# Sharing one Newton inverse-root chain between the two layer norms, and whole-chunk pooling, in the steps that run before the expert tiles

A Trainium2 kernel in raw Bass, reviewed for correctness before it was run.

## The reference

~~~python
import numpy as np
import jax
import jax.numpy as jnp
def _softmax(x, axis=-1):
    return jax.nn.softmax(x, axis=axis)
def _gelu(x):
    return jax.nn.gelu(x, approximate=True)
def _silu(x):
    return jax.nn.silu(x)
def _sigmoid(x):
    return jax.nn.sigmoid(x)
def _layernorm(x, axis=-1, eps=1e-05):
    m = jnp.mean(x, axis=axis, keepdims=True)
    v = jnp.var(x, axis=axis, keepdims=True)
    return (x - m) / jnp.sqrt(v + eps)
def _scatter_add(tgt, idx, src, axis=0):
    return tgt.at[idx].add(src)
def _segment_sum(src, seg, n):
    return jax.ops.segment_sum(src, seg, n)
kernel_name = 'mk_vit_tower_d1_tok_img768_r4_7cfedf'
def setup_inputs(seed: int=0):
    np.random.seed(seed)
    _w = jnp.asarray
    def _rec_inputs():
        import jax
        import jax.numpy as jnp
        _rk = jax.random.key(seed)
        x = -0.000147625 + 0.999875 * jax.random.normal(jax.random.fold_in(_rk, 1), (64, 12, 224, 224), jnp.float32)
        return x
    x = _rec_inputs()
    def _L0_tok_setup():
        import jax, jax.numpy as jnp
        import numpy as np
        IMG = 224
        PATCH = 16
        EMBED = 192
        C = 12
        B = 64
        key = jax.random.key(seed)
        k1, k2 = jax.random.split(key)
        x = jax.random.normal(k1, (B, C, IMG, IMG), dtype=jnp.float32)
        channel_weights = jax.random.normal(k2, (C, EMBED), dtype=jnp.float32)
        return {'x': x, 'channel_weights': channel_weights}
    _L0_tok_all = _L0_tok_setup()
    _L0_tok_in = {k: v for k, v in _L0_tok_all.items() if k in ('channel_weights',)}
    del _L0_tok_all
    def _L0_attn_setup():
        import jax, jax.numpy as jnp
        import numpy as np
        import math
        DIM = 192
        NUM_HEADS = 12
        HEAD_DIM = DIM // NUM_HEADS
        ORDER = 2
        SCALE = HEAD_DIM ** (-0.5)
        key = jax.random.key(seed)
        ks = jax.random.split(key, 5)
        B, N, C = (8, 256, DIM)
        x = jax.random.normal(ks[0], (B, N, C), dtype=jnp.float32)
        w_qkv = jax.random.normal(ks[1], (C, 3 * C), dtype=jnp.float32) * C ** (-0.5)
        w_proj = jax.random.normal(ks[2], (C, C), dtype=jnp.float32) * C ** (-0.5)
        b_proj = jax.random.normal(ks[3], (C,), dtype=jnp.float32) * 0.02
        return {'x': x, 'w_qkv': w_qkv, 'w_proj': w_proj, 'b_proj': b_proj}
    _L0_attn_all = _L0_attn_setup()
    _L0_attn_in = {k: v for k, v in _L0_attn_all.items() if k in ('w_qkv', 'w_proj', 'b_proj')}
    del _L0_attn_all
    def _L0_ffn_setup():
        import jax, jax.numpy as jnp
        import numpy as np
        E, C, F, K = (8, 192, 768, 2)
        key = jax.random.key(seed)
        k0, k1, k2, k3 = jax.random.split(key, 4)
        B, T = (8, 512)
        return {'x': jax.random.normal(k0, (B, T, C), jnp.float32), 'router_w': jax.random.normal(k1, (E, C), jnp.float32) * 0.02, 'w1': jax.random.normal(k2, (E, C, F), jnp.float32) * 0.02, 'b1': jnp.zeros((E, F), jnp.float32), 'w2': jax.random.normal(k3, (E, F, C), jnp.float32) * 0.02, 'b2': jnp.zeros((E, C), jnp.float32)}
    _L0_ffn_all = _L0_ffn_setup()
    _L0_ffn_in = {k: v for k, v in _L0_ffn_all.items() if k in ('router_w', 'w1', 'b1', 'w2', 'b2')}
    del _L0_ffn_all
    return {'x': x, 'L0_tok_channel_weights': _L0_tok_in['channel_weights'], 'L0_attn_w_qkv': _L0_attn_in['w_qkv'], 'L0_attn_w_proj': _L0_attn_in['w_proj'], 'L0_attn_b_proj': _L0_attn_in['b_proj'], 'L0_ffn_router_w': _L0_ffn_in['router_w'], 'L0_ffn_w1': _L0_ffn_in['w1'], 'L0_ffn_b1': _L0_ffn_in['b1'], 'L0_ffn_w2': _L0_ffn_in['w2'], 'L0_ffn_b2': _L0_ffn_in['b2']}
def reference(x, L0_tok_channel_weights, L0_attn_w_qkv, L0_attn_w_proj, L0_attn_b_proj, L0_ffn_router_w, L0_ffn_w1, L0_ffn_b1, L0_ffn_w2, L0_ffn_b2):
    import jax
    import jax.numpy as jnp
    def _L0_tok_ref(x, channel_weights):
        import jax, jax.numpy as jnp
        import numpy as np
        IMG = 224
        PATCH = 16
        EMBED = 192
        C = 12
        B = 64
        Bb, Cc, H, W = x.shape
        K = PATCH
        n = H // K
        pooled = x.reshape(Bb, Cc, n, K, n, K).sum(axis=(3, 5))
        out = jnp.einsum('bcij,ce->bije', pooled, channel_weights)
        return out.reshape(Bb, n * n, EMBED)
    def _L0_attn_ref(x, w_qkv, w_proj, b_proj):
        import jax, jax.numpy as jnp
        import numpy as np
        import math
        DIM = 192
        NUM_HEADS = 12
        HEAD_DIM = DIM // NUM_HEADS
        ORDER = 2
        SCALE = HEAD_DIM ** (-0.5)
        B, N, C = x.shape
        H, Dh = (NUM_HEADS, HEAD_DIM)
        qkv = (x @ w_qkv).reshape(B, N, 3, H, Dh)
        qkv = jnp.transpose(qkv, (2, 0, 3, 1, 4))
        q, k, v = (qkv[0], qkv[1], qkv[2])
        q = q * SCALE
        qk = jnp.einsum('bhnd,bhmd->bhnm', q, k)
        attn = jnp.ones_like(qk)
        x_power = qk
        for i in range(1, ORDER + 1):
            attn = attn + x_power / math.factorial(i)
            if i < ORDER:
                x_power = x_power * qk
        attn = jax.nn.relu(attn)
        attn = attn / jnp.sum(attn, axis=-1, keepdims=True)
        out = jnp.einsum('bhnm,bhmd->bhnd', attn, v)
        out = jnp.transpose(out, (0, 2, 1, 3)).reshape(B, N, C)
        return out @ w_proj + b_proj
    def _L0_ffn_ref(x, router_w, w1, b1, w2, b2):
        import jax, jax.numpy as jnp
        import numpy as np
        E, C, F, K = (8, 192, 768, 2)
        B, T, Cc = x.shape
        flat = x.reshape(-1, Cc)
        logits = flat @ router_w.T
        probs = jax.nn.softmax(logits.astype(jnp.float32), axis=-1)
        top_w, top_i = jax.lax.top_k(probs, K)
        top_w = (top_w / top_w.sum(-1, keepdims=True)).astype(x.dtype)
        out = jnp.zeros_like(flat)
        for e in range(E):
            w_e = jnp.sum(top_w * (top_i == e), axis=-1)[:, None]
            h = jax.nn.gelu(flat @ w1[e] + b1[e], approximate=False)
            out = out + w_e * (h @ w2[e] + b2[e])
        return out.reshape(B, T, Cc)
    h = _L0_tok_ref(x, L0_tok_channel_weights)
    h = h + _L0_attn_ref(_layernorm(h, axis=-1), L0_attn_w_qkv, L0_attn_w_proj, L0_attn_b_proj)
    h = h + _L0_ffn_ref(_layernorm(h, axis=-1), L0_ffn_router_w, L0_ffn_w1, L0_ffn_b1, L0_ffn_w2, L0_ffn_b2)
    return h
_drawn_inputs = setup_inputs
def setup_inputs(seed=0):
    import zlib
    import numpy as np
    out = dict(_drawn_inputs(seed))
    spreads = {'L0_ffn_b1': (0.0, 0.8), 'L0_ffn_b2': (0.0, 2.0)}
    factors = {'L0_attn_w_qkv': 8.0,
     'L0_attn_w_proj': 8.0,
     'L0_attn_b_proj': 172.344,
     'L0_ffn_router_w': 8.0,
     'L0_ffn_w1': 8.0,
     'L0_ffn_w2': 8.0}
    for name, (base, spread) in spreads.items():
        noise = np.random.default_rng([zlib.crc32(name.encode()), seed]).standard_normal(out[name].shape)
        drawn = base * np.exp(spread * noise) if base else spread * noise
        out[name] = jnp.asarray(drawn.astype(out[name].dtype))
    for name, factor in factors.items():
        out[name] = (out[name] * factor).astype(out[name].dtype)
    return out
~~~

## The kernel before

This version passed the check below.

Parts that the change does not touch are left out, as marked.

~~~python
from contextlib import ExitStack
import numpy as np
import concourse.bass as bass
from concourse import mybir
ALU = mybir.AluOpType
ACT = mybir.ActivationFunctionType
F32 = mybir.dt.float32
F32R = mybir.dt.float32r
BF16 = mybir.dt.bfloat16
I32 = mybir.dt.int32
U32 = mybir.dt.uint32
AX = mybir.AxisListType
B, C, IMG, PATCH = 64, 12, 224, 16
G = IMG // PATCH
NTOK = G * G
E = 192
HEADS, HD = 12, 16
NE, FF = 8, 768
EPS = 1e-5
IPS = 4
STEPS = B // IPS
TOK = NTOK // 2
NT = 2 * IPS
RP = 112
RT = IPS * NTOK // RP
assert RT * RP == IPS * NTOK
EIGHTH = PATCH * PATCH // 8
GROUPS = IPS * C // 16
NSUM = GROUPS * NTOK
U = C + 1
NF = U * (U + 1) // 2
FOFF = [sum(U - a for a in range(i)) for i in range(U)]
HV = HD + 1
NV = HEADS * HV
ATT = E + U
KA = (ATT + 1) // 2
KB = ATT - KA
RES = E + NE
ROW = E + NE + 1
T = 512
TP = T // 128
MC = FF // 128
KH = E // 2
KB1 = E - 128
HF = FF // 2
FB = 5
TOKENS = B * NTOK
CAP = TOKENS + 4 * T
IDLE = NE * CAP
CHUNKS = 14
XSLOTS = 7
HALVES = 2
SUMS = NSUM // (CHUNKS * HALVES)
TILES_PER_STEP = 3
PRO = 4
WIDE = 4
MIDDLE = (STEPS - PRO + WIDE) * TILES_PER_STEP
SURE = (STEPS - PRO + 2) * TILES_PER_STEP
TU = TP // 2
TAIL = 3
TILES = MIDDLE + TAIL * TILES_PER_STEP
# ... lines 62 to 71 left out
_C = {}
_W = 0
# ... lines 74 to 79 left out
CONSTS = _W
def constants():
# ... lines 82 to 88 left out
    put("spread", np.tile(np.eye(C), (1, IPS)), C)
# ... lines 90 to 107 left out
    put("iota", np.tile(np.arange(NE), (128, 1)), 128)
    put("base", np.tile(np.arange(NE) * CAP, (128, 1)), 128)
# ... lines 110 to 113 left out
STEP_ALONE = """S3 P P P P P P P P P P P P P P P P S4 S5 P P S6.0 S6.1 P S6.2 P S6.3 S7.0 P P S7.1 P P S8.0 P S8.1 P S8.2 P P S8.3
    T1 S10 T2 R V.0 V.1 S11 V.2 V.3 S9 Q0 Q1 Q2 Q3""".split()
ORDER = [
# ... lines 117 to 123 left out
LAST = """S3 P P P P P P P P P P S4 S5 P P P G0 G4 S6.0 S6.1 S6.2 S6.3 S7.0 P S7.1 P P G5 G1 P S8.0 S8.1 S8.2 S8.3 S10
    R V.0 S11 V.1 V.2 S9 V.3 Q0 Q1 Q2 Q3 P P P G2 P P P P G3 P P P P""".split()
TAIL_ORDER = [
# ... lines 127 to 131 left out
PARTS = CHUNKS * HALVES
LOW_BY_DVE = (0, 1, 2)
assert STEP_ALONE.count("P") == sum(o.count("P") for o in ORDER) == LAST.count("P") == PARTS
def vit_layer(nc, x, cw, w_qkv, w_proj, b_proj, router, w1, b1, w2, b2, consts, padids, out):
    rows_d = nc.dram_tensor("rows_d", [IDLE + T, ROW], F32, kind="Internal").ap()
    b2_d = nc.dram_tensor("b2_d", [NE, 3, E], BF16, kind="Internal").ap()
    with ExitStack() as ctx:
        def sb(name, shape, dt=F32):
            return ctx.enter_context(nc.sbuf_tensor(name, shape, dt))
        def sem(name):
            return ctx.enter_context(nc.semaphore(name))
        ps = ctx.enter_context(nc.psum_tensor("ps", [128, 8, 512], F32))
# ... lines 144 to 147 left out
        small = sb("small", [C, 4])
        smallr = sb("smallr", [NE, 4])
        resA = sb("resA", [KA, RES])
        resB = sb("resB", [KB, RES])
        score = sb("score", [NF, HEADS, NF])
        b2s = sb("b2s", [NE, 3, E], BF16)
        pad = sb("pad", [128, TP, ROW])
        padi = sb("padi", [128, TP], I32)
        xbuf = sb("xbuf", [128, XSLOTS, HALVES, SUMS, EIGHTH])
        red = sb("red", [128, NSUM])
        mixg = sb("mixg", [128, GROUPS, 2 * IPS * C])
        prod = sb("prod", [128, NT, C])
        var1 = sb("var1", [TOK, NT])
        rstd1 = sb("rstd1", [TOK, NT])
        newton = sb("newton", [RP, 2, NT])
        phi = sb("phi", [TOK, NT, NF])
        gts = sb("gts", [U, IPS, NF])
        phiT = sb("phiT", [NF, NT * TOK])
        gws = sb("gws", [NF, IPS, NV])
        us = sb("us", [NF, HEADS, IPS, HV])
        rden = sb("rden", [TOK, 2, HEADS])
        att = sb("att", [TOK, NT, ATT])
        attA = sb("attA", [KA, NT * TOK])
        attB = sb("attB", [KB, NT * TOK])
        h1s = sb("h1s", [RP, RT, RES])
        stats = sb("stats", [RP, RT, 6])
        mv = sb("mv", [RP, RT, 2])
        var2 = sb("var2", [RP, RT])
        rstd2 = sb("rstd2", [RP, RT])
        shift2 = sb("shift2", [RP, RT])
        top = sb("top", [RP, RT, NE])
        topi = sb("topi", [RP, RT, NE], U32)
        gap = sb("gap", [RP, RT])
        th = sb("th", [RP, RT])
        idxf = sb("idxf", [RP, 2, RT])
        hot = sb("hot", [RP, 2 * RT, NE])
        hotw = sb("hotw", [RP, 2 * RT, NE])
        gk = sb("gk", [RP, 2, RT])
        mask = sb("mask", [RP, (RT + 1) * NE], BF16)
        ids = sb("ids", [RP, RT])
        base = sb("base", [128, NE])
# ... lines 189 to 249 left out
        SETUP = {
# ... lines 251 to 257 left out
        s_set = {e: sem(f"set_{e}") for e in SETUP}
        def given(engine, name, ins):
            ins.then_inc(s_set[engine], 1)
        def set_wait(eng, engine, name):
            eng.wait_ge(s_set[engine], SETUP[engine].index(name) + 1)
# ... lines 263 to 265 left out
        s_dvg = sem("dve_gate")
        s_pooled = sem("pooled")
        s_mix = sem("mix_ready")
        s_phi = sem("phi_ready")
# ... lines 270 to 275 left out
        s_res, s_h1 = sem("residual_ready"), sem("residual_copied")
        s_gap, s_th, s_norm = sem("gap_ready"), sem("tanh_ready"), sem("rows_normalised")
        s_mask, s_rank = sem("mask_ready"), sem("rank_ready")
        s_slots = sem("slots_ready")
# ... lines 280 to 284 left out
        s_h, s_hT = sem("hidden_ready"), sem("hidden_gelu")
        s_n, s_y, s_ys = sem("chunk_added"), sem("y_ready"), sem("y_scaled")
        s_gate = sem("gate_ready")
        s_avail = sem("lists_counted")
        s_waits = sem("waits_passed")
        s_ends = sem("list_ends_ready")
        NUMB, TURN, RESB = (1, 2, 0, 1), (2, 0, 1, 2), (0, 1, 2, 0)
        USES = ("M0", "M1", "M2", "X0", "M3", "X1", "M4", "M5")
        def bank(b, name):
            return 3 + (len(USES) * b + USES.index(name)) % 3
        in_tail = [False]
        at_end = [False]
        rank_bank, lone = [2], [False]
        def groups(j):
            if isinstance(j, int):
                return TP if j < MIDDLE else TU
            return TU if in_tail[0] else TP
        def ybank(g, b, n):
            return 6 + n // 2 if g == TP else (0, 6, 7)[b % 3]
        def yout(g, b, n):
            return ps[:, ybank(g, b, n), (n % 2) * E:(n % 2 + 1) * E]
        def adds_before(j):
            if groups(j) == TP:
                return j * (16 * TP) + 16 * TP
            return (j - MIDDLE) * (16 * TU) + 16 * TP * (MIDDLE + 1)
        def factors(h):
            return ps[0:NF, 3 + h % FB, 0:4 * NF].rearrange("p (a b f) -> p b a f", a=2, b=2)
        now = [0, -1]
        def loads_to(ahead, each):
            return (now[0] + (now[1] + ahead) // TILES_PER_STEP) * each + each
        wv3 = const("wvinit", U).rearrange("p (h v) -> p h v", h=HEADS)
        outv = out[0:TOKENS].rearrange("(s u p) e -> s p u e", u=RT, p=RP)
        def tiles_do(eng, handlers, s=None, i=None, with_tiles=True, with_step=True, pooling=True, last=False):
            part = 0
            lone[0] = not with_tiles and not last
            rank_bank[0] = 6 if lone[0] else 2
            lists = [LAST if last else STEP_ALONE]
            if with_tiles:
                lists = TAIL_ORDER if at_end[0] else ORDER
            for b, names in enumerate(lists):
                for name in names:
                    before = name[0] == "<"
                    if name[before] in "LBJHFMWZXNYAI":
                        if with_tiles and name[before] in handlers:
                            now[:] = [i, b - before]
                            handlers[name[before]](i * TILES_PER_STEP + b - before, (b - before) % 3,
                                                   *([int(name[before + 1:])] if name[before + 1:] else []))
                    elif name[0] == "P":
                        if with_step and pooling and "P" in handlers:
                            handlers["P"](s, part)
                        part += 1
                    elif with_step:
                        stage, quarter = (name.split(".") + [""])[0:2] if name[0] != "Q" else ("Q", name[1:])
                        if stage in handlers:
                            handlers[stage](s, *([int(quarter)] if quarter else []))
        def schedule(eng, handlers, before_tail=None):
            tiles_do(eng, handlers, s=0, with_tiles=False)
            for s in range(1, PRO - 1):
                tiles_do(eng, handlers, s=s, with_tiles=False)
            tiles_do(eng, handlers, s=PRO - 1, with_tiles=False, last=True)
            with eng.Fori(PRO, STEPS - 1) as s:
                tiles_do(eng, handlers, s=s, i=s - PRO)
# ... lines 347 to 357 left out
        def pair(q):
            return range(2 * q, min(2 * q + 2, RT))
        def after_first(s):
            return not isinstance(s, int) or s > 0
        def later(stage):
# ... lines 363 to 368 left out
        def _(sp):
            sp.dma_start(cst[:], consts).then_inc(d_cst, 16)
            def load_chunk(s, k):
                sp.dma_start(xbuf[:, k % XSLOTS].rearrange("p h n w -> p (h n w)"),
                             x[bass.ds(s * (CHUNKS * 128) + k * 128, 128)]).then_inc(d_x[k % XSLOTS], 16)
            for dst, src in ((cws[:], cw), (rts[:], router)):
                sp.dma_start(dst, src).then_inc(d_cw, 16)
            for k in range(XSLOTS):
                load_chunk(0, k)
            for k in range(CHUNKS):
                sp.wait_ge(s_pooled, HALVES * (k + 1))
                load_chunk((k + XSLOTS) // CHUNKS, (k + XSLOTS) % CHUNKS)
            set_wait(sp, "pool", "pad")
            sp.dma_start(rows_d[IDLE:IDLE + T].rearrange("(p n) c -> p n c", n=TP), pad[:]).then_inc(d_pad, 16)
            sp.dma_start(out[TOKENS:TOKENS + T].rearrange("(p n) c -> p n c", n=TP),
# ... lines 384 to 388 left out
            def P(s, p):
                k = p // HALVES + XSLOTS
                if p % HALVES == HALVES - 1 and (k < CHUNKS or steps_left[0]):
                    sp.wait_ge(s_pooled, s * PARTS + PARTS + p + 1)
                    load_chunk(s + 1 + k // CHUNKS, k % CHUNKS)
            def load_rows(j, buf, listed, first=False):
                wait_first(sp, s_pick, j + 1)
                row = sp.value_load(seli[0:1, buf, 0:1], min_val=0, max_val=IDLE)
# ... lines 397 to 402 left out
                sp.dma_start(xr[:, buf, 0:g], rows_d[bass.ds(row, 128 * g)]
                             .rearrange("(p n) c -> p n c", n=g)).then_inc(d_rows[buf], 16)
            def load_w1(j, buf, first=False):
                wait_first(sp, s_pick, j + 1)
                e = sp.value_load(seli[0:1, buf, 1:2], min_val=0, max_val=NE - 1)
# ... lines 408 to 461 left out
            for buf in range(3):
# ... lines 463 to 465 left out
                sp.wait_ge(d_late[buf], 48 * loads)
        @block.gpsimd
        def _(pool):
            pool.sem_inc(s_free, 2)
            given("pool", "zeros", nc.gpsimd.memset(pad[:], 0.0))
            nc.gpsimd.memset(phi[:, :, 0:1], 1.0)
            nc.gpsimd.memset(att[:, :, ATT - 1:ATT], 1.0)
            nc.gpsimd.memset(mask[:], 0.0)
            nc.gpsimd.memset(ones[:], 1.0)
            nc.gpsimd.memset(idle[:], 0.0)
            nc.gpsimd.memset(cwT[:, :, 0:1], 0.0)
            nc.gpsimd.memset(b2t[:], 0.0)
            given("pool", "fills", nc.gpsimd.memset(rstd1[:], 1.0))
            pool.wait_ge(d_w, 16 * 9)
            set_wait(pool, "pool", "zeros")
            given("pool", "pad", nc.gpsimd.tensor_copy(pad[:, :, ROW - 1:ROW].bitcast(I32), padi[:].unsqueeze(2)))
            def Q(s, q):
                wait_first(pool, s_norm, s * 4 + q + 1)
                if q == 0:
                    wait_first(pool, s_slots, s + 1)
                for t in pair(q):
                    if t in (3, 6):
                        wait_first(pool, d_scat, s * (32 * RT) + t * 32)
                    for k in range(2):
                        pool.indirect_dma_start(
                            rows_d, bass.IndirectOffsetOnAxis(ap=sloti[:, k * RT + t:k * RT + t + 1], axis=0),
                            rows[:, t, :], None).then_inc(d_scat, 16)
            def F(j, b):
                pool.wait_ge(d_add, adds_before(j))
                pool.sem_inc(s_free, 1)
            def A(j, b):
                g = groups(j)
                pool.wait_ge(s_idx, j + 1)
                wait_first(pool, s_ys, j * TP + 2 * TP)
                for n in range(g):
                    pool.indirect_dma_start(
                        out, bass.IndirectOffsetOnAxis(ap=ridx[:, b, n:n + 1], axis=0),
                        ys[:, b, n, :], None, compute_op=ALU.add).then_inc(d_add, 16)
            def H(j, b, m):
                if not at_end[0]:
                    wait_first(pool, s_h, j * MC + m + 1)
            def Z(j, b, q):
                if at_end[0] or b % 3 in LOW_BY_DVE:
                    return
                nb = (b + 1) % 3
                cols = slice(q * FF // 2, (q + 1) * FF // 2)
                if q == 0 and b - 1 in LOW_BY_DVE:
                    pool.wait_ge(s_w1l, j * 2 + 2)
                pool.wait_ge(s_w1h, j * 2 + 3 + q)
                nc.gpsimd.tensor_tensor(w1l[:, :, cols], w1r[:, nb, q], w1h[:, :, cols].bitcast(F32),
                                        ALU.subtract).then_inc(s_w1l, 1)
            wait_first(pool, d_pad, 32)
            for n in range(TP):
                pool.indirect_dma_start(
                    out, bass.IndirectOffsetOnAxis(ap=padi[:, n:n + 1], axis=0),
                    pad[:, n, 0:E], None, compute_op=ALU.add).then_inc(d_add, 16)
            schedule(pool, {"Q": Q, "H": H, "F": F, "A": A, "Z": Z})
        @block.scalar
        def _(act):
# ... lines 525 to 548 left out
            def S3(s):
                act.wait_ge(s_g, s + 1)
                copy(gts[:].rearrange("p i f -> p (i f)"), ps[0:U, 0, 0:IPS * NF]).then_inc(s_gts, 1)
                act.wait_ge(s_phT, s + 1)
                copy(phiT[:].rearrange("p (a b) -> p a b", a=2), ps[0:NF, 1:3, 0:IPS * TOK]).then_inc(s_phTs, 1)
            def S4(s):
                act.wait_ge(s_gw, s + 1)
# ... lines 556 to 562 left out
            def S7(s, g):
                act.wait_ge(s_turn, s * 4 + 2 * g + 1)
                copy(attA[:, g * IPS * TOK:(g + 1) * IPS * TOK],
                     ps[0:KA, TURN[2 * g], 0:IPS * TOK]).then_inc(s_tA, 1)
                act.wait_ge(s_turn, s * 4 + 2 * g + 2)
                copy(attB[:, g * IPS * TOK:(g + 1) * IPS * TOK],
                     ps[0:KB, TURN[2 * g + 1], 0:IPS * TOK]).then_inc(s_tB, 1)
            def S8(s, q):
                if q == 0:
# ... lines 572 to 577 left out
            def V(s, q):
                if q == 0:
                    act.wait_ge(s_gap, s + 1)
                    nc.scalar.activation(th[:], gap[:], ACT.Tanh, scale=0.5).then_inc(s_th, 1)
                    if after_first(s):
                        act.wait_ge(d_scat, s * (32 * RT))
# ... lines 584 to 587 left out
            def M(j, b, m):
# ... lines 589 to 593 left out
                nc.scalar.activation(hid[:, m % 3, 0:128 * g], ps[:, bank(b, f"M{m}"), 0:128 * g], ACT.Gelu,
                                     bias=b1s[:, b, m:m + 1]).then_inc(s_hT, 1)
            def W(j, b, q, first=False):
                nb = (b + 1) % 3
                cols = slice(q * FF // 2, (q + 1) * FF // 2)
# ... lines 599 to 650 left out
        def _(pe):
# ... lines 652 to 662 left out
            given("pe", "turned", last)
            set_wait(pe, "pool", "fills")
            set_wait(pe, "dve", "cwT")
            for hf in range(2):
# ... lines 667 to 706 left out
            def S1(s):
                pe.wait_ge(s_pooled, s * PARTS + PARTS)
                for hf in range(2):
                    for g in range(GROUPS):
# ... lines 711 to 776 left out
            def M(j, b, m):
# ... lines 778 to 792 left out
                last.then_inc(s_h, 1)
            def X(j, b, q, first=False):
                nb = (b + 1) % 3
                if q == 0:
# ... lines 797 to 803 left out
            def N(j, b, m):
# ... lines 805 to 811 left out
                for n in range(g):
                    cols = slice(n * 128, (n + 1) * 128)
                    if m == 0 and n % 2 == 0:
                        pe.wait_ge(s_ys, j * TP + (n + 2 if g == TP else 0))
                        mm(ps[:, ybank(g, b, n), 0:2 * E].rearrange("p (a e) -> p a e", a=2), ones[:],
                           b2t[:, b, :].unsqueeze(1).to_broadcast([128, 2, E]), start=True, stop=False)
# ... lines 818 to 839 left out
            for h in range(HEADS):
# ... lines 841 to 846 left out
                if h == 1:
                    S1(0)
                elif h == FB - 1:
                    S3(0)
                elif h == 8:
                    S4(0)
            set_wait(pe, "dve", "score")
            def T1(s):
                pe.wait_ge(s_h1, s * 4 + 2)
                S1(s + 1)
            schedule(pe, {"S1": S1, "T1": T1, "S3": later(S3), "S4": later(S4), "S5": S5, "S6": S6, "S7": S7, "S8": S8,
                          "S9": S9, "M": M, "X": X, "N": N, "G2": G2, "G3": G3})
        @block.vector
        def _(dve):
            V = nc.vector
            links = {"step": 44, "pick": 6, "gate": 1}
            own_sem = {"step": s_dve, "pick": s_dvp, "gate": s_dvg}
            pos_ = {k: 0 for k in links}
            def mark(ins, kind="step"):
                pos_[kind] += 1
                return ins.then_inc(own_sem[kind], 1)
            def own(i, kind="step", alone=False):
                wait = wait_first if alone else type(dve).wait_ge
                wait(dve, own_sem[kind], i * links[kind] + pos_[kind])
            def bc(ap, n):
                return ap.unsqueeze(len(ap.shape)).to_broadcast(list(ap.shape) + [n])
            def P(s, p, first=False):
                k, h = p // HALVES, p % HALVES
                if p == 0 and not first:
                    dve.wait_ge(s_mix, s + 1)
                if h == 0:
                    dve.wait_ge(d_x[k % XSLOTS], (s + 1) * (16 * CHUNKS // XSLOTS) + 16 * (k // XSLOTS) + 16)
                V.tensor_reduce(red[:, p * SUMS:(p + 1) * SUMS], xbuf[:, k % XSLOTS, h], AX.X,
                                ALU.add).then_inc(s_pooled, 1)
            n_set = [0]
            n_early = [0]
            def link(ins):
                n_set[0] += 1
                ins.then_inc(s_dvs, 1)
                dve.wait_ge(s_dvs, n_set[0])
            pooled = iter(range(PARTS))
            def pool_first(n):
                for _ in range(n):
                    P(-1, next(pooled), first=True)
            dve.wait_ge(d_cst, 16)
            V.tensor_copy(repeat.rearrange("p (k u) -> p k u", u=8),
                          const("ident", IPS * C)[:, 0:IPS * C].unsqueeze(2).to_broadcast([IPS * C, IPS * C, 8]))
            V.tensor_copy(base[:], const("base"))
            V.scalar_tensor_tensor(out=cons, in0=const("iota"), scalar=1.0 / (2 * NE), in1=const("base"),
                                   op0=ALU.mult, op1=ALU.add)
            V.tensor_copy(lists[:, 1, :], const("iota"))
            V.tensor_copy(ids[:], const("ids", RP))
            given("dve", "copies", V.tensor_copy(tri[:], const("tri", RP)))
            dve.wait_ge(d_cw, 32)
            link(V.tensor_reduce(small[:, 0:1], cws[:], AX.X, ALU.add))
            link(V.tensor_scalar(small[:, 1:2], small[:, 0:1], -1.0 / E, None, ALU.mult))
            given("dve", "cwc", V.tensor_scalar(cwc[:], cws[:], small[:, 1:2], None, ALU.add))
            link(V.tensor_reduce(smallr[:, 0:1], rts[:], AX.X, ALU.add))
            link(V.tensor_scalar(smallr[:, 1:2], smallr[:, 0:1], -1.0 / E, None, ALU.mult))
            given("dve", "router", V.tensor_scalar(rts[:], rts[:], smallr[:, 1:2], None, ALU.add))
            pool_first(1)
            set_wait(dve, "pe", "turned")
# ... lines 909 to 911 left out
            set_wait(dve, "pe", "gram")
            given("dve", "gram", V.tensor_scalar(gram[:, 0:C], ps[0:C, 2, 0:C], 1.0 / E, None, ALU.mult))
            set_wait(dve, "pe", "wide")
            given("dve", "wide", V.tensor_copy(gram[:, C:C + IPS * C], ps[0:C, 2, 64:64 + IPS * C]))
            set_wait(dve, "pe", "blocks")
            given("dve", "mix", V.tensor_tensor(mix[:, IPS * C:2 * IPS * C], ps[0:IPS * C, 2, 128:128 + IPS * C],
                                                const("block", IPS * C), ALU.mult))
            pool_first(2)
            set_wait(dve, "pe", "mixg")
            given("dve", "mixg", V.tensor_copy(mixg[:].rearrange("p g n -> p (g n)"),
                                               ps[:, 7, 0:GROUPS * 2 * IPS * C]))
            pool_first(4)
            dve.wait_ge(d_w, 16 * 9)
            link(V.tensor_copy(b2s[:, 0], b2f[:, 0]))
            link(V.tensor_tensor(b2f[:, 1], b2f[:, 0], b2s[:, 0], ALU.subtract))
            link(V.tensor_copy(b2s[:, 1], b2f[:, 1]))
            link(V.tensor_tensor(b2f[:, 0], b2f[:, 1], b2s[:, 1], ALU.subtract))
            given("dve", "b2", V.tensor_copy(b2s[:, 2], b2f[:, 0]))
            def inverse_root(s, y, v):
                p, n = y.shape
                squares, halves = newton[0:p, 0, 0:n], newton[0:p, 1, 0:n]
                mark(V.tensor_scalar(y.bitcast(I32), v.bitcast(I32), -0.5, float(0x5f3759df), ALU.mult, ALU.add))
                own(s)
                for _ in range(3):
                    mark(V.tensor_tensor(squares, y, y, ALU.mult))
                    own(s)
                    mark(V.scalar_tensor_tensor(out=halves, in0=squares, scalar=-0.5, in1=v,
                                                op0=ALU.mult, op1=ALU.mult))
                    own(s)
                    mark(V.scalar_tensor_tensor(out=y, in0=halves, scalar=1.5, in1=y,
                                                op0=ALU.add, op1=ALU.mult))
                    own(s)
            att_ch = att[:, :, E:E + C]
            def S2(s, round=None):
                if round is None:
                    round = s
                dve.wait_ge(s_mix, s + 1)
                mixed = ps[0:TOK, 1, 0:192].rearrange("p (a b c) -> p a b c", a=2, b=2 * IPS)
                att4 = att_ch.rearrange("p (b a) c -> p a b c", a=2)
                mark(V.tensor_copy(att4, mixed[:, :, 0:IPS]))
                own(round)
                mark(V.tensor_tensor(prod[0:TOK].rearrange("p (b a) c -> p a b c", a=2), att4, mixed[:, :, IPS:2 * IPS],
                                     ALU.mult))
                own(round)
                mark(V.tensor_reduce(var1[:], prod[0:TOK], AX.X, ALU.add))
                own(round)
                mark(V.tensor_scalar(var1[:], var1[:], EPS, None, ALU.add))
                own(round)
                inverse_root(round, rstd1[:], var1[:])
                mark(V.tensor_tensor(phi[:, :, 1:U], att_ch, bc(rstd1[:], C), ALU.mult))
                own(round)
                for i in range(1, U):
                    last = V.tensor_tensor(phi[:, :, FOFF[i]:FOFF[i] + U - i], phi[:, :, i:U],
                                           phi[:, :, i:i + 1].to_broadcast([TOK, NT, U - i]), ALU.mult)
                last.then_inc(s_phi, 1)
            ahead = []
            def T2(s):
                before = pos_["step"]
                S2(s + 1, s)
                ahead.append(pos_["step"] - before)
            def S6(s, q):
                dve.wait_ge(s_num, s * 4 + q + 1)
                num = ps[0:TOK, NUMB[q], 0:2 * NV].rearrange("p (a h v) -> p a h v", a=2, h=HEADS)
                if q:
                    dve.wait_ge(s_att, s * 4 + q)
                mark(V.reciprocal(rden[:].unsqueeze(3), num[:, :, :, HD:HV]))
                own(s)
                V.tensor_tensor(att[:, 2 * q:2 * q + 2, 0:E].rearrange("p a (h d) -> p a h d", h=HEADS),
                                num[:, :, :, 0:HD], bc(rden[:], HD), ALU.mult).then_inc(s_att, 1)
            def S8(s, q):
                dve.wait_ge(s_h1, s * 4 + q + 1)
                for t in pair(q):
                    V.bn_stats(stats[:, t, :], h1s[:, t, 0:E])
                    last = V.max(top[:, t, :], h1s[:, t, E:RES])
                mark(last)
            def S10(s):
                own(s, alone=True)
                for t in range(RT):
                    V.bn_aggr(mv[:, t, :], stats[:, t, :])
                    last = V.max_index(topi[:, t, :], top[:, t, :], h1s[:, t, E:RES])
                mark(last)
                own(s, alone=True)
                V.tensor_scalar(var2[:].unsqueeze(2), mv[:, :, 1:2], EPS, None, ALU.add)
                V.tensor_tensor(gap[:].unsqueeze(2), top[:, :, 0:1], top[:, :, 1:2], ALU.subtract)
                mark(V.tensor_copy(idxf[:].rearrange("p k t -> p t k"), topi[:, :, 0:2]))
                own(s)
                mark(V.tensor_tensor(hot[:], bc(idxf[:].rearrange("p k t -> p (k t)"), NE),
                                     const("iota", RP).unsqueeze(1).to_broadcast([RP, 2 * RT, NE]), ALU.is_equal))
                own(s)
                V.tensor_tensor(mask[:, 0:RT * NE].rearrange("p (t e) -> p t e", t=RT), hot[:, 0:RT, :],
                                hot[:, RT:2 * RT, :], ALU.add).then_inc(s_mask, 1)
            def R(s):
                inverse_root(s, rstd2[:], var2[:])
                V.scalar_tensor_tensor(out=shift2[:].unsqueeze(2), in0=mv[:, :, 0:1], scalar=-1.0,
                                       in1=rstd2[:].unsqueeze(2), op0=ALU.mult, op1=ALU.mult)
                V.tensor_tensor(gap[:], gap[:], rstd2[:], ALU.mult).then_inc(s_gap, 1)
            def S11(s):
                if after_first(s):
                    dve.wait_ge(d_scat, s * (32 * RT))
                mark(V.tensor_copy(rows[:, :, ROW - 1:ROW].bitcast(I32), ids[:].unsqueeze(2)))
                own(s)
                mark(V.tensor_scalar(ids[:], ids[:], float(IPS * NTOK), None, ALU.add))
                dve.wait_ge(s_th, s + 1)
                V.tensor_scalar(gk[:, 0], th[:], 0.5, 0.5, ALU.mult, ALU.add)
                mark(V.tensor_scalar(gk[:, 1], th[:], -0.5, 0.5, ALU.mult, ALU.add))
                own(s)
                mark(V.tensor_tensor(hotw[:], hot[:], bc(gk[:].rearrange("p k t -> p (k t)"), NE), ALU.mult))
                own(s)
                mark(V.tensor_tensor(rows[:, :, E:E + NE], hotw[:, 0:RT, :], hotw[:, RT:2 * RT, :], ALU.add))
            def S9(s):
                dve.wait_ge(s_rank, s + 1)
                own(s)
                mark(V.tensor_tensor(pos[:].rearrange("p (t e) -> p t e", t=RT),
                                ps[0:RP, rank_bank[0], 0:RT * NE].rearrange("p (t e) -> p t e", t=RT),
                                base[0:RP].unsqueeze(1).to_broadcast([RP, RT, NE]), ALU.add))
                own(s)
                mark(V.tensor_tensor(base[:], ps[:, rank_bank[0], RT * NE:(RT + 1) * NE], base[:], ALU.add))
                own(s)
                mark(V.tensor_tensor(hotw[:].rearrange("p (k t) e -> p k (t e)", k=2),
                                     hot[:].rearrange("p (k t) e -> p k (t e)", k=2),
                                     pos[:].unsqueeze(1).to_broadcast([RP, 2, RT * NE]), ALU.mult))
                own(s)
                V.tensor_reduce(sloti[:], hotw[:], AX.X, ALU.max).then_inc(s_slots, 1)
                if ahead:
                    assert pos_["step"] == links["step"] + ahead.pop(), pos_
                    pos_["step"] -= links["step"]
                else:
                    assert pos_["step"] == links["step"], pos_
# ... lines 1040 to 1047 left out
            def L(j, b):
                nb = (b + 2) % 3
                pos_["pick"] = 0
                def then(ins, alone=False):
                    mark(ins, "pick")
                    own(j + 2, "pick", alone)
# ... lines 1054 to 1062 left out
                assert pos_["pick"] == links["pick"], pos_
            def X(j, b, q, first=False):
                nb = (b + 1) % 3
                g = groups(j + 1)
                if q == 0:
# ... lines 1068 to 1076 left out
                    own(j + 1, "gate")
                    V.tensor_reduce(gate[:, nb, 0:g], gmul[:, 0:g], AX.X, ALU.add).then_inc(s_gate, 1)
                else:
                    dve.wait_ge(s_xa, j * 2 + 4)
# ... lines 1081 to 1105 left out
            def G2(s):
                now[:] = [0, -1]
                primed.append(True)
                X(-1, -1, 0, first=True)
                X(-1, -1, 1)
                I(-1, -1)
# ... lines 1112 to 1116 left out
            given("dve", "amat", V.scalar_tensor_tensor(
                out=amat[:], in0=ps[0:U, 6, 0:HEADS * U].rearrange("p (h u) -> p h u", h=HEADS), scalar=HD ** -0.5,
                in1=const("e00", U).unsqueeze(1).to_broadcast([U, HEADS, U]), op0=ALU.mult, op1=ALU.add))
            set_wait(dve, "pool", "fills")
            pool_first(PARTS - 12)
            for _ in range(2):
                P(0, n_early[0])
                n_early[0] += 1
            S2(0)
            for h in range(HEADS):
                if h in (2, 4, 6, 8, 10):
                    for _ in range(1):
                        P(0, n_early[0])
                        n_early[0] += 1
                set_wait(dve, "act", f"factors{h}")
                if h:
                    set_wait(dve, "dve", f"score{h - 1}")
                link(V.tensor_tensor(atmp[:], factors(h)[:, 0], afac[:, h % 2], ALU.mult))
                given("dve", f"score{h}", V.tensor_tensor(score[:, h, :], atmp[:, 0], atmp[:, 1], ALU.add))
            set_wait(dve, "dve", f"score{HEADS - 1}")
            given("dve", "score", V.tensor_scalar(score[0:1, :, 0:1], score[0:1, :, 0:1], 0.5, None, ALU.add))
            def P_left(s, p):
                if after_first(s) or p >= n_early[0]:
                    P(s, p)
            schedule(dve, {"P": P_left, "S1": S1, "S2": S2, "T2": T2, "S6": S6, "S8": S8, "S10": S10, "R": R,
                           "S11": S11, "S9": S9, "L": L, "X": X, "I": I, "Z": Z, "G0": G0, "G1": G1, "G2": G2},
                     before_tail=list_ends)
    return nc
_INS = ["x", "L0_tok_channel_weights", "L0_attn_w_qkv", "L0_attn_w_proj", "L0_attn_b_proj", "L0_ffn_router_w",
        "L0_ffn_w1", "L0_ffn_b1", "L0_ffn_w2", "L0_ffn_b2"]
def kernel(**inputs):
    import concourse.bacc as bacc
    from concourse.bass_utils import run_bass_kernel_spmd as run
    nc = bacc.Bacc("TRN2", target_bir_lowering=False, num_devices=1)
    arrays, args = {}, []
    def give(name, a):
        arrays[name] = np.ascontiguousarray(a)
        args.append(nc.dram_tensor(name, arrays[name].shape, mybir.dt.from_np(arrays[name].dtype),
                                   kind="ExternalInput").ap())
    for name in _INS:
        a = np.asarray(inputs[name])
        if name == "L0_ffn_b1":
            a = a.reshape(NE, MC, 128).transpose(0, 2, 1)
        elif name == "L0_ffn_w1":
            a = np.concatenate([a, a[:, 128:]], 1).reshape(NE, 2, 128, 2, HF).transpose(0, 2, 3, 1, 4).reshape(NE, 128, 2 * FF)
        elif name == "L0_ffn_w2":
            a = a.reshape(NE, MC, 128, E).transpose(0, 2, 1, 3).reshape(NE, 128, MC * E)
        elif name == "x":
            a = a.reshape(STEPS, GROUPS, 16, G, 8, 2, G, PATCH).transpose(0, 2, 4, 1, 3, 6, 5, 7)
            a = a.reshape(STEPS, 128, CHUNKS, HALVES * SUMS * EIGHTH).transpose(0, 2, 1, 3)
            a = a.reshape(STEPS * CHUNKS * 128, HALVES * SUMS * EIGHTH)
        give(name, a)
    for name, a in zip(("consts", "padids"), constants()):
        give(name, a)
    args.append(nc.dram_tensor("result", (TOKENS + T, E), F32, kind="ExternalOutput").ap())
# ... lines 1172 to 1175 left out
~~~

## The change

The change shortens the vector engine's work in the opening steps, where no expert tiles run beside it. The variances and inverse roots of both layer norms move into the shared tensors `vars_` and `roots`. `T2` can then run one Newton chain for the next step's first norm and the current step's second norm, and `R` only adds the chain's ten counts to keep 44 per step. Pooling in those steps reduces both halves of a chunk in one instruction and raises `s_pooled` by two.

~~~diff
--- before.py
+++ after.py
@@ -156,11 +156,13 @@
         xbuf = sb("xbuf", [128, XSLOTS, HALVES, SUMS, EIGHTH])
         red = sb("red", [128, NSUM])
         mixg = sb("mixg", [128, GROUPS, 2 * IPS * C])
         prod = sb("prod", [128, NT, C])
-        var1 = sb("var1", [TOK, NT])
-        rstd1 = sb("rstd1", [TOK, NT])
-        newton = sb("newton", [RP, 2, NT])
+        vars_ = sb("vars", [RP, NT + RT])
+        roots = sb("roots", [RP, NT + RT])
+        var1, var2 = vars_[0:TOK, 0:NT], vars_[:, NT:NT + RT]
+        rstd1, rstd2 = roots[0:TOK, 0:NT], roots[:, NT:NT + RT]
+        newton = sb("newton", [RP, 2, NT + RT])
         phi = sb("phi", [TOK, NT, NF])
         gts = sb("gts", [U, IPS, NF])
         phiT = sb("phiT", [NF, NT * TOK])
         gws = sb("gws", [NF, IPS, NV])
@@ -171,10 +173,8 @@
         attB = sb("attB", [KB, NT * TOK])
         h1s = sb("h1s", [RP, RT, RES])
         stats = sb("stats", [RP, RT, 6])
         mv = sb("mv", [RP, RT, 2])
-        var2 = sb("var2", [RP, RT])
-        rstd2 = sb("rstd2", [RP, RT])
         shift2 = sb("shift2", [RP, RT])
         top = sb("top", [RP, RT, NE])
         topi = sb("topi", [RP, RT, NE], U32)
         gap = sb("gap", [RP, RT])
@@ -293,9 +293,9 @@
         def bank(b, name):
             return 3 + (len(USES) * b + USES.index(name)) % 3
         in_tail = [False]
         at_end = [False]
-        rank_bank, lone = [2], [False]
+        rank_bank, lone, early = [2], [False], [False]
         def groups(j):
             if isinstance(j, int):
                 return TP if j < MIDDLE else TU
             return TU if in_tail[0] else TP
@@ -316,8 +316,9 @@
         outv = out[0:TOKENS].rearrange("(s u p) e -> s p u e", u=RT, p=RP)
         def tiles_do(eng, handlers, s=None, i=None, with_tiles=True, with_step=True, pooling=True, last=False):
             part = 0
             lone[0] = not with_tiles and not last
+            early[0] = not with_tiles
             rank_bank[0] = 6 if lone[0] else 2
             lists = [LAST if last else STEP_ALONE]
             if with_tiles:
                 lists = TAIL_ORDER if at_end[0] else ORDER
@@ -474,9 +475,9 @@
             nc.gpsimd.memset(ones[:], 1.0)
             nc.gpsimd.memset(idle[:], 0.0)
             nc.gpsimd.memset(cwT[:, :, 0:1], 0.0)
             nc.gpsimd.memset(b2t[:], 0.0)
-            given("pool", "fills", nc.gpsimd.memset(rstd1[:], 1.0))
+            given("pool", "fills", nc.gpsimd.memset(roots[:], 1.0))
             pool.wait_ge(d_w, 16 * 9)
             set_wait(pool, "pool", "zeros")
             given("pool", "pad", nc.gpsimd.tensor_copy(pad[:, :, ROW - 1:ROW].bitcast(I32), padi[:].unsqueeze(2)))
             def Q(s, q):
@@ -861,24 +862,29 @@
             V = nc.vector
             links = {"step": 44, "pick": 6, "gate": 1}
             own_sem = {"step": s_dve, "pick": s_dvp, "gate": s_dvg}
             pos_ = {k: 0 for k in links}
-            def mark(ins, kind="step"):
-                pos_[kind] += 1
-                return ins.then_inc(own_sem[kind], 1)
+            ROOT = 10
+            def mark(ins, kind="step", n=1):
+                pos_[kind] += n
+                return ins.then_inc(own_sem[kind], n)
             def own(i, kind="step", alone=False):
                 wait = wait_first if alone else type(dve).wait_ge
                 wait(dve, own_sem[kind], i * links[kind] + pos_[kind])
             def bc(ap, n):
                 return ap.unsqueeze(len(ap.shape)).to_broadcast(list(ap.shape) + [n])
-            def P(s, p, first=False):
+            def P(s, p, first=False, whole=False):
                 k, h = p // HALVES, p % HALVES
                 if p == 0 and not first:
                     dve.wait_ge(s_mix, s + 1)
                 if h == 0:
                     dve.wait_ge(d_x[k % XSLOTS], (s + 1) * (16 * CHUNKS // XSLOTS) + 16 * (k // XSLOTS) + 16)
-                V.tensor_reduce(red[:, p * SUMS:(p + 1) * SUMS], xbuf[:, k % XSLOTS, h], AX.X,
-                                ALU.add).then_inc(s_pooled, 1)
+                if whole:
+                    V.tensor_reduce(red[:, p * SUMS:(p + HALVES) * SUMS].rearrange("p (h n) -> p h n", h=HALVES),
+                                    xbuf[:, k % XSLOTS], AX.X, ALU.add).then_inc(s_pooled, HALVES)
+                else:
+                    V.tensor_reduce(red[:, p * SUMS:(p + 1) * SUMS], xbuf[:, k % XSLOTS, h], AX.X,
+                                    ALU.add).then_inc(s_pooled, 1)
             n_set = [0]
             n_early = [0]
             def link(ins):
                 n_set[0] += 1
@@ -926,11 +932,11 @@
             link(V.tensor_tensor(b2f[:, 1], b2f[:, 0], b2s[:, 0], ALU.subtract))
             link(V.tensor_copy(b2s[:, 1], b2f[:, 1]))
             link(V.tensor_tensor(b2f[:, 0], b2f[:, 1], b2s[:, 1], ALU.subtract))
             given("dve", "b2", V.tensor_copy(b2s[:, 2], b2f[:, 0]))
-            def inverse_root(s, y, v):
-                p, n = y.shape
-                squares, halves = newton[0:p, 0, 0:n], newton[0:p, 1, 0:n]
+            def inverse_root(s, which):
+                y, v = roots[:, which], vars_[:, which]
+                squares, halves = newton[:, 0, which], newton[:, 1, which]
                 mark(V.tensor_scalar(y.bitcast(I32), v.bitcast(I32), -0.5, float(0x5f3759df), ALU.mult, ALU.add))
                 own(s)
                 for _ in range(3):
                     mark(V.tensor_tensor(squares, y, y, ALU.mult))
@@ -941,9 +947,9 @@
                     mark(V.scalar_tensor_tensor(out=y, in0=halves, scalar=1.5, in1=y,
                                                 op0=ALU.add, op1=ALU.mult))
                     own(s)
             att_ch = att[:, :, E:E + C]
-            def S2(s, round=None):
+            def S2(s, round=None, both=False):
                 if round is None:
                     round = s
                 dve.wait_ge(s_mix, s + 1)
                 mixed = ps[0:TOK, 1, 0:192].rearrange("p (a b c) -> p a b c", a=2, b=2 * IPS)
@@ -952,23 +958,23 @@
                 own(round)
                 mark(V.tensor_tensor(prod[0:TOK].rearrange("p (b a) c -> p a b c", a=2), att4, mixed[:, :, IPS:2 * IPS],
                                      ALU.mult))
                 own(round)
-                mark(V.tensor_reduce(var1[:], prod[0:TOK], AX.X, ALU.add))
+                mark(V.tensor_reduce(var1, prod[0:TOK], AX.X, ALU.add))
                 own(round)
-                mark(V.tensor_scalar(var1[:], var1[:], EPS, None, ALU.add))
+                mark(V.tensor_scalar(var1, var1, EPS, None, ALU.add))
                 own(round)
-                inverse_root(round, rstd1[:], var1[:])
-                mark(V.tensor_tensor(phi[:, :, 1:U], att_ch, bc(rstd1[:], C), ALU.mult))
+                inverse_root(round, slice(0, NT + RT) if both else slice(0, NT))
+                mark(V.tensor_tensor(phi[:, :, 1:U], att_ch, bc(rstd1, C), ALU.mult))
                 own(round)
                 for i in range(1, U):
                     last = V.tensor_tensor(phi[:, :, FOFF[i]:FOFF[i] + U - i], phi[:, :, i:U],
                                            phi[:, :, i:i + 1].to_broadcast([TOK, NT, U - i]), ALU.mult)
                 last.then_inc(s_phi, 1)
             ahead = []
             def T2(s):
                 before = pos_["step"]
-                S2(s + 1, s)
+                S2(s + 1, s, both=True)
                 ahead.append(pos_["step"] - before)
             def S6(s, q):
                 dve.wait_ge(s_num, s * 4 + q + 1)
                 num = ps[0:TOK, NUMB[q], 0:2 * NV].rearrange("p (a h v) -> p a h v", a=2, h=HEADS)
@@ -990,9 +996,9 @@
                     V.bn_aggr(mv[:, t, :], stats[:, t, :])
                     last = V.max_index(topi[:, t, :], top[:, t, :], h1s[:, t, E:RES])
                 mark(last)
                 own(s, alone=True)
-                V.tensor_scalar(var2[:].unsqueeze(2), mv[:, :, 1:2], EPS, None, ALU.add)
+                V.tensor_scalar(var2.unsqueeze(2), mv[:, :, 1:2], EPS, None, ALU.add)
                 V.tensor_tensor(gap[:].unsqueeze(2), top[:, :, 0:1], top[:, :, 1:2], ALU.subtract)
                 mark(V.tensor_copy(idxf[:].rearrange("p k t -> p t k"), topi[:, :, 0:2]))
                 own(s)
                 mark(V.tensor_tensor(hot[:], bc(idxf[:].rearrange("p k t -> p (k t)"), NE),
@@ -1000,12 +1006,15 @@
                 own(s)
                 V.tensor_tensor(mask[:, 0:RT * NE].rearrange("p (t e) -> p t e", t=RT), hot[:, 0:RT, :],
                                 hot[:, RT:2 * RT, :], ALU.add).then_inc(s_mask, 1)
             def R(s):
-                inverse_root(s, rstd2[:], var2[:])
-                V.scalar_tensor_tensor(out=shift2[:].unsqueeze(2), in0=mv[:, :, 0:1], scalar=-1.0,
-                                       in1=rstd2[:].unsqueeze(2), op0=ALU.mult, op1=ALU.mult)
-                V.tensor_tensor(gap[:], gap[:], rstd2[:], ALU.mult).then_inc(s_gap, 1)
+                if not lone[0]:
+                    inverse_root(s, slice(NT, NT + RT))
+                shifts = V.scalar_tensor_tensor(out=shift2[:].unsqueeze(2), in0=mv[:, :, 0:1], scalar=-1.0,
+                                                in1=rstd2.unsqueeze(2), op0=ALU.mult, op1=ALU.mult)
+                if lone[0]:
+                    mark(shifts, n=ROOT)
+                V.tensor_tensor(gap[:], gap[:], rstd2, ALU.mult).then_inc(s_gap, 1)
             def S11(s):
                 if after_first(s):
                     dve.wait_ge(d_scat, s * (32 * RT))
                 mark(V.tensor_copy(rows[:, :, ROW - 1:ROW].bitcast(I32), ids[:].unsqueeze(2)))
@@ -1135,9 +1144,12 @@
                 given("dve", f"score{h}", V.tensor_tensor(score[:, h, :], atmp[:, 0], atmp[:, 1], ALU.add))
             set_wait(dve, "dve", f"score{HEADS - 1}")
             given("dve", "score", V.tensor_scalar(score[0:1, :, 0:1], score[0:1, :, 0:1], 0.5, None, ALU.add))
             def P_left(s, p):
-                if after_first(s) or p >= n_early[0]:
+                if early[0] and (after_first(s) or p > n_early[0]):
+                    if p % HALVES == 0:
+                        P(s, p, whole=True)
+                elif after_first(s) or p >= n_early[0]:
                     P(s, p)
             schedule(dve, {"P": P_left, "S1": S1, "S2": S2, "T2": T2, "S6": S6, "S8": S8, "S10": S10, "R": R,
                            "S11": S11, "S9": S9, "L": L, "X": X, "I": I, "Z": Z, "G0": G0, "G1": G1, "G2": G2},
                      before_tail=list_ends)
~~~

## The check

The check is the build for the chip, then a run in the instruction-level simulator with its race detector on. The run must end, and the outputs must be finite and agree with the reference within bounds. The ways it can end:

A. it passes
B. a data race: two accesses to the same memory (SBUF, PSUM or DRAM) that nothing orders, a PSUM bank conflict among them
C. a semaphore race: a wait that different increments can meet, or an increment or clear that is not ordered with a wait and can change what the wait sees
D. deadlock or hang: instructions wait on each other for ever, whether the build finds the cycle, the simulator stops, or the run times out
E. NaN or inf turns up in an output or on the way
F. wrong values: finite, but they differ from the reference by more than the check allows
G. a read of memory that was never written or still holds another tile's data, or an access out of bounds
H. the build refuses the kernel: no space, an operand or instruction that the hardware rules do not allow, or a check of the builder such as low-precision accumulation
I. the chip stops the program with an error

## The review, before the run

**Shared root tensors (least trust).** `vars_` is `[RP, NT + RT]` = [112, 15].
- Its writers are `var1 = vars_[0:TOK, 0:NT]` (rows 0–97, columns 0–7) and `var2 = vars_[:, NT:NT + RT]` (rows 0–111, columns 8–14).
- Rows 98–111 of columns 0–7 have no writer. The only fill is `nc.gpsimd.memset(roots[:], 1.0)`, which covers the result tensor and not the input.

The old `inverse_root` took `p, n = y.shape` and stayed inside 98 partitions for the first norm. The new one uses `y, v = roots[:, which], vars_[:, which]`, so all 112 partitions are read even with `slice(0, NT)`. The first call is `S2(0)`, during set-up.

Tracing the 14 × 8 unwritten words:
- The seed reads them as int32 bits, so it gives some finite number. With all-ones bits that is about 1.3e19, whose square, 1.7e38, is still finite.
- The next `scalar_tensor_tensor` for `halves` uses `in1=v` as fp32. The simulator's fill for unwritten memory is NaN, so `halves` and then `y` become NaN in those rows.
- The fill of `roots` does not help, because the seed overwrites it before any read.

Visible consumers use `rstd1 = roots[0:TOK, 0:NT]` and `rstd2 = roots[:, NT:NT + RT]`, and none of the vector ops among them mixes partitions. The NaN should therefore never reach `out`. If only final outputs are tested, the run passes; if instruction results are tested for finiteness, it stops in `S2(0)`.

**Count of `s_dve`.**
- The contributions per step are S6 4, S8 4, S10 3, S2 15, R 10, S11 5 and S9 3, which is 44.
- In lone steps `R` adds `mark(shifts, n=ROOT)` = 10, matching one seed plus nine Newton steps.
- `LAST` has `lone[0]` false and no `T2`, so `R` runs its own chain there.
- No `own` falls between `T2` and `R` that would need an intermediate value.

**Order of `var2` and `rstd2`.**
- `S10` writes `var2` before the marked `idxf` copy and waits on that copy. `T2` follows in `STEP_ALONE`, so its read is ordered.
- `rstd2` is now written in `T2(s)`, earlier than before. Its readers on another engine should be the scalar engine's `V(s-1)`. `S8(s)` on the vector engine waits for `s_h1` of step s, which the scalar engine raises after `V.3` of step s-1, so this is safe.
- `shift2` and `gap` in `R` come after the waits inside `T2`, so they are safe.
- In loop steps `S2` writes columns 0–7 while the scalar engine may read columns 8–14. The bytes are disjoint.

**Pooling.**
- `n_early` is 2 + 5 = 7. In step 0, p = 7 goes through the half path, and p = 8, 10, … 26 go whole. Later early steps run p = 0, 2, … 26 whole.
- Every step that pools still adds 28, so `s * PARTS + PARTS` on the tensor engine is met exactly. The loader's waits fall on odd p, meaning even counts, and are also met.
- The `s_mix` guard at p = 0 and the `d_x` wait at h = 0 both run in the whole path.
- Shapes are [128, 2, 21, 32] into [128, 2, 21], and the columns `p * SUMS` to `(p + 2) * SUMS` match the old layout.
- `early[0]` is false inside the loop, so halves return there.

**Build.**
- `newton` grows by 56 bytes per partition, which is a small space risk.
- `then_inc` with 10 or 2 on compute instructions is new in the code shown. The Trainium skill's main page says compute semaphores increment by 1, so some risk of refusal remains.
- The slices, `bitcast` and `unsqueeze` on views follow uses already in the kernel.

**Fill before use.** `set_wait(dve, "pool", "fills")` still precedes `S2(0)`, so the Pool write to `roots` is ordered before the vector engine's.

**Numerics.** The written lanes compute the same formula as before.

Everything except the 14 unwritten partitions closes.

Chances: A 0.23, B 0.03, C 0.02, D 0.02, E 0.48, F 0.02, G 0.14, H 0.05, I 0.01.

Forecast: E

## The result

The version read memory that it had not written, or went out of bounds.

~~~text
RuntimeError: Attempt to read data for sbuf tensor vars (id: 21) accessed memory that's partially uninitialized
~~~

## The repair

A later version passed the same check. Against the failing version:

~~~diff
--- before.py
+++ after.py
@@ -470,18 +470,19 @@
             pool.sem_inc(s_free, 2)
             given("pool", "zeros", nc.gpsimd.memset(pad[:], 0.0))
             nc.gpsimd.memset(phi[:, :, 0:1], 1.0)
             nc.gpsimd.memset(att[:, :, ATT - 1:ATT], 1.0)
             nc.gpsimd.memset(mask[:], 0.0)
             nc.gpsimd.memset(ones[:], 1.0)
             nc.gpsimd.memset(idle[:], 0.0)
             nc.gpsimd.memset(cwT[:, :, 0:1], 0.0)
             nc.gpsimd.memset(b2t[:], 0.0)
+            nc.gpsimd.memset(vars_[:], 1.0)
             given("pool", "fills", nc.gpsimd.memset(roots[:], 1.0))
             pool.wait_ge(d_w, 16 * 9)
             set_wait(pool, "pool", "zeros")
             given("pool", "pad", nc.gpsimd.tensor_copy(pad[:, :, ROW - 1:ROW].bitcast(I32), padi[:].unsqueeze(2)))
             def Q(s, q):
                 wait_first(pool, s_norm, s * 4 + q + 1)
                 if q == 0:
                     wait_first(pool, s_slots, s + 1)
                 for t in pair(q):
~~~

## Why

**The fault.** The change puts both variances into one tensor of 112 partitions and 15 columns:

`vars_ = sb("vars", [RP, NT + RT])`

Its two writers do not cover it. `var1` is `vars_[0:TOK, 0:NT]`, which is partitions 0–97 and columns 0–7. `var2` is `vars_[:, NT:NT + RT]`, which is all 112 partitions and columns 8–14. Partitions 98–111 of columns 0–7, 14 × 8 = 112 words, are written by nothing shown.

The reader did change its extent. The old `inverse_root` took `p, n = y.shape`, so the first norm ran on 98 partitions. The new one begins with `y, v = roots[:, which], vars_[:, which]`. Whatever slice of columns it is given, it reads all 112 partitions.

**The order of events.** The first call in the vector engine's program is in `S2(0)`, during set-up.

1. `V.tensor_reduce(var1, prod[0:TOK], AX.X, ALU.add)` and the `EPS` addition write 98 partitions.
2. `inverse_root(round, slice(0, NT))` issues the seed, which reads `v.bitcast(I32)` over 112 partitions.

That operand is 98 written partitions and 14 unwritten ones. This fits the message about `sbuf tensor vars` being "partially uninitialized". The read itself is refused, so no Newton step has yet carried a NaN from the unwritten words into `halves` or `y`.

The fill that existed could not help. `memset(roots[:], 1.0)` covers the result of the chain, and the seed overwrites that region before anything reads it.

**The repair.** One line removes the fault: `nc.gpsimd.memset(vars_[:], 1.0)`.

- It stands before the marked memset of `roots` in the same Pool queue. The vector engine already has `set_wait(dve, "pool", "fills")` ahead of `S2(0)`, so the new write needs no further semaphore.
- The value 1.0 is a sound operand for the chain, and the spare words keep it, because no writer touches them. The seed rebuilds `y` from `v` at every call, so nothing grows from step to step.

This cures the undefined read. It changes no result that the shown code uses: the chain's output in those partitions lies outside `rstd1 = roots[0:TOK, 0:NT]` and outside the columns of `rstd2`. Narrowing only the calls with `slice(0, NT)` to 98 partitions would not be enough (not run). The joint chain in `T2` covers columns 0–14 on 112 partitions and would read the same spare words.

**What has nothing to do with it.** The repair's diff adds that line alone, and the repaired version passes. So the joint chain, `mark(shifts, n=ROOT)` with its increment of 10, the whole-chunk pooling with its increment of `HALVES`, and the larger `newton` all stand under this check.

**What is not settled.** The message names the tensor, not the instruction. That the seed in `S2(0)` is the failing read is inferred from code order, since it is the first read of `vars_` that covers unwritten words.

## On a chip

Nothing shown ran on a chip. By the code, the spare partitions would hold leftover bits and yield arbitrary roots that no shown line outside the chain reads, and the Trainium skill's page on VectorE's perf modes describes each partition lane as an independent pipeline, so the outputs should not change. On that reading only the checker objects.

## The review in hindsight

The review found the cause exactly: the "14 × 8 unwritten words", the new reader's 112 partitions, `S2(0)` as the place, and the fill that covers `roots` and not `vars_`. It then chose E, and gave G a chance of 0.14.

The step that went wrong is "The seed reads them as int32 bits, so it gives some finite number." It assumed that the read would be let through and followed the values to the first NaN, in `halves`. The seed instruction, with `v.bitcast(I32)` as its input, is already a read of memory that was never written, and it comes two instructions before that NaN, with `squares` between. In order of events, G comes before E. Casting the operand to an integer type hides a NaN from the arithmetic; it does not make the bytes written.

Of the other conclusions, the count of 44 on `s_dve`, the pooling totals, the order of `var2` and `rstd2`, and the legality of larger increments were accepted in the repaired version, which keeps all of them.

## What to carry to other kernels

When tensors with different partition counts are merged into one, set each writer's rectangle against the reader's, and list the words that only the reader covers. Fill the operand that is read; a fill of a result that is overwritten first protects nothing. A read of never-written bytes can stop the run by itself, even where the results are discarded, so ask what the first reading instruction does before following the value further.
